# A change to a kernel

A Trainium2 kernel in raw Bass. Each change is traced through the code before it is run; then its result is given, and at the end why.

## The inputs

The reference program's inputs, by name, type and shape:

~~~text
L0_attn_x: float32 [4, 2048, 512]
L0_attn_W_kv_down: float32 [512, 128]
L0_attn_W_k_up: float32 [128, 512]
L0_attn_W_v_up: float32 [128, 512]
L0_attn_W_q: float32 [512, 512]
L0_attn_W_q_rope: float32 [512, 32]
L0_attn_W_k_rope: float32 [128, 32]
L0_attn_W_o: float32 [512, 512]
L0_ffn_W_r: float32 [512, 512]
L0_ffn_W_k: float32 [512, 512]
L0_ffn_W_v: float32 [512, 512]
L0_ffn_mu_r: float32 [512]
L0_ffn_mu_k: float32 [512]
L0_c: float32 [4, 512]
L0_wmod: float32 [512, 3072]
~~~

## The kernel

This version passes the check below. Parts that the changes do not touch are left out, as marked.

~~~python
from contextlib import ExitStack
import concourse.bass as bass
from concourse import mybir
F32 = mybir.dt.float32
F32R = mybir.dt.float32r
ALU = mybir.AluOpType
ACT = mybir.ActivationFunctionType
AX_X = mybir.AxisListType.X
P = 128
NB, T, D = 4, 2048, 512
NH, HD, DR = 16, 32, 32
DC = 128
CH = 512
NCH = NB * T // CH
TCH = T // CH
NC = D // P
TB = CH // P
GH = P // HD
NG = NH // GH
NU = NG * NB
# ... lines 21 to 23 left out
def as_f32(ap):
    return ap.bitcast(F32)
def waits(eng, *pairs):
    pairs = [(sem, v if isinstance(v, int) else eng.snap(v)) for sem, v in pairs]
    for sem, v in pairs:
        eng.wait_ge(sem, v)
def wait_alone(eng, sem, value, mark):
    eng.wait_ge(sem, value)
    eng.sem_inc(mark, 1)
def three_pass(mm, out, stat, mov, first=True, last=True):
    mm(out, stat[0], mov[0], start=first, stop=False)
    mm(out, stat[1], mov[0], start=False, stop=False)
    return mm(out, stat[0], mov[1], start=False, stop=last)
def setup(nc, keep, dram, scratch, prj):
    with ExitStack() as ctx:
        sb = lambda n, s, d: ctx.enter_context(nc.sbuf_tensor("mod_" + n, s, d))
        sem = lambda n: ctx.enter_context(nc.semaphore("mod_" + n))
# ... lines 41 to 45 left out
        graw, gabs, gate = (sb(n, [NB, 2, D], F32) for n in ("graw", "gabs", "gate"))
        ps_col = ctx.enter_context(nc.psum_tensor("mod_ps_col", [P, 4, NC, NB], F32))
        ps_row = ctx.enter_context(nc.psum_tensor("mod_ps_row", [NB, 6, D], F32))
        c_in, w_in = sem("c_in"), [sem(f"w_in{part}") for part in range(6)]
# ... lines 50 to 52 left out
        w_hi, w_lo = sem("w_hi"), sem("w_lo")
# ... lines 54 to 73 left out
        def _(pool):
            pool.memset(keep["ident_f"][:], 0.0).then_inc(fill, 1)
            pool.memset(keep["mask_qk"][:], 0.0).then_inc(fill, 1)
# ... lines 77 to 82 left out
        def _(dve):
# ... lines 84 to 97 left out
            for i, part in enumerate(COLUMN_PARTS):
                dve.wait_ge(row_ready, i + 1)
                dve.tensor_copy(rows[:, i, :], ps_row[:, part, :]).then_inc(rows_ready, 1)
# ... lines 101 to 113 left out
            for i, (raw, (hi, lo)) in enumerate(prj["weights"]):
                dve.wait_ge(w_hi, i + 1)
                dve.tensor_tensor(lo[:], raw[:], as_f32(hi[:]), ALU.subtract).then_inc(w_lo, 1)
        @block.tensor
        def _(pe):
            pe.wait_ge(s_ready, 1)
            for part in COLUMN_PARTS + GATE_PARTS:
                pe.wait_ge(w_in[part], 16)
                for c in range(NC):
                    mm = pe.matmul(ps_row[:, part, :], s_t[:, c, :], wmod[:, c, part * D:(part + 1) * D],
                                   start=(c == 0), stop=(c == NC - 1))
                mm.then_inc(row_ready, 1)
            pe.wait_ge(filled, 2)
            for i in range(4):
                pe.wait_ge(rows_ready, i + 1)
                for c in range(NC):
                    mm = pe.transpose(ps_col[:, i, c, :], rows[:, i, c * P:(c + 1) * P], keep["ident_f"][0:NB, 0:NB])
                mm.then_inc(col_ready, 1)
# ... lines 132 to 135 left out
def load_projection(sp, dram, prj):
    w_in, x_v = prj["w_in"], dram["x"].rearrange("b (t m p) d -> (b t) p m d", m=TB, p=P)
    sp.dma_start(prj["x_sb"][:], x_v[0]).then_inc(prj["x_in"], 16)
    (draw, _), (qrraw, _), (wraw, _), (krraw, _), (upraw, _) = prj["weights"]
    sp.dma_start(draw[:], dram["w_down"].rearrange("(c p) n -> p c n", p=P)).then_inc(w_in, 16)
    qr = dram["w_qr"].rearrange("(c p) n -> p c n", p=P)
    sp.dma_start(qrraw[:, :, 0:DR], qr).then_inc(w_in, 16)
    sp.dma_start(qrraw[:, :, DR:DR + DR // 2], qr[:, :, DR // 2:]).then_inc(w_in, 16)
    sp.dma_start(qrraw[:, :, DR + DR // 2:], qr[:, :, 0:DR // 2]).then_inc(w_in, 16)
    sp.dma_start(wraw[:], dram["w_q"].rearrange("(c p) n -> p c n", p=P)).then_inc(w_in, 16)
    sp.dma_start(krraw[:, 0:DR], dram["w_kr"]).then_inc(w_in, 16)
    sp.dma_start(krraw[:, DR:DR + DR // 2], dram["w_kr"][:, DR // 2:]).then_inc(w_in, 16)
    sp.dma_start(krraw[:, DR + DR // 2:], dram["w_kr"][:, 0:DR // 2]).then_inc(w_in, 16)
    sp.dma_start(upraw[:, 0, :], dram["w_kup"]).then_inc(w_in, 16)
    sp.dma_start(upraw[:, 1, :], dram["w_vup"]).then_inc(w_in, 16)
    sp.dma_start(prj["rot_tab"][:], dram["rope"][0]).then_inc(prj["tab_in"], 16)
def projection_buffers(nc, ctx):
    sb = lambda n, s, d: ctx.enter_context(nc.sbuf_tensor("prj_" + n, s, d))
    pair = lambda n, s: (sb(n + "_hi", s, F32R), sb(n + "_lo", s, F32R))
# ... lines 155 to 158 left out
    for n in ("w_in", "x_in", "tab_in"):
        prj[n] = ctx.enter_context(nc.semaphore("prj_" + n))
    return prj
def projection(nc, keep, dram, scratch, prj, ops):
    with ExitStack() as ctx:
        sb = lambda n, s, d: ctx.enter_context(nc.sbuf_tensor("prj_" + n, s, d))
        sem = lambda n: ctx.enter_context(nc.semaphore("prj_" + n))
        pair = lambda n, s: (sb(n + "_hi", s, F32R), sb(n + "_lo", s, F32R))
        w_down, w_qr, w_q, w_kr, w_up = (w for raw, w in prj["weights"])
        x_sb, rot_tab, x_in, tab_in = (prj[n] for n in ("x_sb", "rot_tab", "x_in", "tab_in"))
# ... lines 169 to 181 left out
        ps_t = ctx.enter_context(nc.psum_tensor("prj_ps_t", [P, NC, CH], F32))
        ps = ctx.enter_context(nc.psum_tensor("prj_ps_proj", [P, 4, CH], F32))
# ... lines 184 to 192 left out
        IDX = {g: i for i, g in enumerate(GRP)}
# ... lines 194 to 203 left out
        sp_mark, dve_mark = sem("sp_mark"), sem("dve_mark")
        block = ctx.enter_context(nc.Block())
        @block.sync
        def _(sp):
            x_v = dram["x"].rearrange("b (t m p) d -> (b t) p m d", m=TB, p=P)
            sp.wait_ge(xn_ready, TB)
            sp.dma_start(x_sb[:], x_v[1]).then_inc(x_in, 16)
# ... lines 211 to 213 left out
            def body(n, load_x, load_tab):
                if load_x:
                    wait_alone(sp, xn_ready, TB * (n + 1) + TB, sp_mark)
                    sp.dma_start(x_sb[:], x_v[n + 2]).then_inc(x_in, 16)
                wait_alone(sp, hi_ready, len(HI) * n + HI["q3"], sp_mark)
                sp.dma_start(to["q_hi"][n], as_f32(q[0][:])).then_inc(st_q, 16)
                wait_alone(sp, *was_taken("q3", n), sp_mark)
                wait_alone(sp, *was_taken("q2", n), sp_mark)
                wait_alone(sp, *was_taken("q1", n), sp_mark)
                wait_alone(sp, *was_taken("q0", n), sp_mark)
                sp.dma_start(to["q_lo"][n], as_f32(q[1][:])).then_inc(st_q, 16)
                wait_alone(sp, rot_hi, 2 * n + 2, sp_mark)
                if load_tab:
                    sp.dma_start(rot_tab[:], dram["rope"][n + 1]).then_inc(tab_in, 16)
                for j in range(2):
                    sp.dma_start(to_r[0][j][n], as_f32(rot[0][:, j, :])).then_inc(st_r, 16)
                wait_alone(sp, rot_lo, 2 * n + 2, sp_mark)
                for j in range(2):
                    sp.dma_start(to_r[1][j][n], as_f32(rot[1][:, j, :])).then_inc(st_r, 16)
                wait_alone(sp, hi_ready, len(HI) * n + HI["k3"], sp_mark)
                sp.dma_start(to["k_hi"][n], as_f32(k[0][:])).then_inc(st_k, 16)
                for g in ("k3", "k2", "k1", "k0"):
                    wait_alone(sp, *was_taken(g, n), sp_mark)
                sp.dma_start(to["k_lo"][n], as_f32(k[1][:])).then_inc(st_k, 16)
                for g in ("v0", "v1", "v2", "v3"):
                    wait_alone(sp, *was_taken(g, n), sp_mark)
# ... lines 240 to 251 left out
        def _(dve):
            for t in taken:
                dve.sem_inc(t, 1)
            def layernorm(n):
                dve.wait_ge(x_in, 16 * n + 16)
                for m in range(TB):
                    dve.bn_stats(stats[:, m, :], x_sb[:, m, :]).then_inc(bn_done, 1)
# ... lines 259 to 263 left out
            def normalise(n, reuse):
# ... lines 265 to 267 left out
                for m in range(TB):
                    dve.tensor_scalar(xn[:, m, :], x_sb[:, m, :], mv[:, m, 0:1], rstd[:, m:m + 1],
                                      ALU.subtract, ALU.mult).then_inc(xn_ready, 1)
            def modulate(n, reuse):
                for c in range(NC):
# ... lines 273 to 275 left out
                    dve.tensor_scalar(h_f[:, c, :], ps_t[:, c, :], keep["mod"][:, 1, c, bass.ds(n, 1)],
                                      keep["mod"][:, 0, c, bass.ds(n, 1)], ALU.mult, ALU.add).then_inc(hf_ready, 1)
# ... lines 278 to 289 left out
            def low_part(g, dst, hi, n, store, per):
# ... lines 291 to 294 left out
                dve.tensor_tensor(dst, ps[:, b, :], as_f32(hi), ALU.subtract).then_inc(taken[b], 1)
# ... lines 296 to 323 left out
        def _(act):
            for s in (st_q, st_k, st_v, st_r):
                act.sem_inc(s, 1)
            def split_h(n, c, reuse):
# ... lines 328 to 330 left out
                act.copy(h[0][:, c, :], h_f[:, c, :]).then_inc(hhi_ready, 1)
            def high_part(g, dst, n, store, per):
# ... lines 333 to 335 left out
                act.copy(dst, ps[:, IDX[g] % 4, :]).then_inc(hi_ready, 1)
            def take_v(m, n):
# ... lines 338 to 340 left out
                act.copy(v_sb[:, :, m, :], ps[:, b, :].rearrange("p (g c) -> p g c", g=NG)).then_inc(taken[b], 1)
            def rotary_high(j, n):
                act.wait_ge(rot_sum, 2 * n + j + 1)
                act.wait_ge(st_r, 64 * n + 1)
                act.copy(rot[0][:, j, :], rot_f[:, j, :]).then_inc(rot_hi, 1)
# ... lines 346 to 370 left out
        def _(pool):
            def inv_std(n):
                pool.wait_ge(veps_done, n + 1)
                pool.tensor_tensor(rstd[:], veps[:], keep["minus_half"][:], ALU.pow).then_inc(rstd_done, 1)
            def low_h(n):
                for c in range(NC):
                    pool.wait_ge(hhi_ready, NC * n + c + 1)
                    pool.tensor_tensor(h[1][:, c, :], h_f[:, c, :], as_f32(h[0][:, c, :]), ALU.subtract).then_inc(hlo_ready, 1)
            def low_rotary(j, n):
                pool.wait_ge(rot_hi, 2 * n + j + 1)
                pool.tensor_tensor(rot[1][:, j, :], rot_f[:, j, :], as_f32(rot[0][:, j, :]), ALU.subtract).then_inc(rot_lo, 1)
# ... lines 382 to 394 left out
        def _(pe):
            mm = pe.matmul
            def transposes(n, reuse):
# ... lines 398 to 400 left out
                for c in range(NC):
                    for m in range(TB):
                        last = pe.transpose(ps_t[:, c, m * P:(m + 1) * P], xn[:, m, c * P:(c + 1) * P], keep["ident_f"][:])
                    last.then_inc(t_ready, 1)
            def over_channels(g, w, lo_col, width, n):
                pe.wait_ge(*bank_free(g, n))
                for c in range(NC):
                    if IDX[g] == 0:
                        pe.wait_ge(hlo_ready, NC * n + c + 1)
                    last = three_pass(mm, ps[0:width, IDX[g] % 4, :],
                                      [a[:, c, lo_col:lo_col + width] for a in w], [a[:, c, :] for a in h],
                                      first=(c == 0), last=(c == NC - 1))
                last.then_inc(grp_ready, 1)
            def from_latent(g, stat, mov, width, n):
                pe.wait_ge(*bank_free(g, n))
                three_pass(mm, ps[0:width, IDX[g] % 4, :], stat, mov).then_inc(grp_ready, 1)
# ... lines 417 to 439 left out
STEPS = [TB * (j + 1) for j in range(TCH)]
FIRST = [sum(STEPS[:j]) for j in range(TCH)]
NSTEP = sum(STEPS)
RING = 5
# ... lines 444 to 446 left out
SHARE_OF = ("TTTT", "GGGGTGGG", "GGGTGGGGTGGG", "GGGTGGGTGGGGTGGG")
# ... lines 448 to 457 left out
def max_pieces(j):
    return [(j, hh, r, kc) for kc in range(j + 1) for hh in range(GH) for r in range(TB)]
def room(s):
    if s == NSTEP:
        return CH // 2
    return step_width(s) * (2 if any(s - FIRST[j] in (2, 3) for j in range(1, TCH)) else 5) // 5
def maximum_plan():
    plan = {t: [] for t in range(NU * NSTEP)}
    early = lambda it: it[-1] == 0
    spans = []
    for u in range(NU):
# ... lines 469 to 471 left out
        else:
            spans += [(u - 1, mine[0] + [it for it in mine[2] if early(it)] + mine[1], range(23, NSTEP + 1)),
                      (u, [it for it in mine[2] if not early(it)] + mine[3], range(2, 22))]
    for u, items, steps in spans:
        seen, done = 0, 0
        for s in steps:
            seen += room(s)
            upto = len(items) * seen // sum(map(room, steps))
            plan[NSTEP * u + s] += items[done:upto]
            done = upto
    for t in range(NU * NSTEP - 1, -1, -1):
        for it in plan[t]:
            if it[2] != "turn" and it[1:] == max_pieces(it[1])[-1]:
                plan[t + 1].append((*it[:2], "turn"))
    return plan
def operands(nc, ctx):
    sb = lambda n, s, d: ctx.enter_context(nc.sbuf_tensor("att_" + n, s, d))
# ... lines 489 to 496 stand in the diff
        return scratch[a][i % NCH][:, None, :].broadcast_to([DR, GH, CH])
    def load_q_a(u, j):
        i = TCH * u + j
        for row, src in ((0, heads["q_hi"][i]), (HD, rotary("qr_hi", i)),
                         (2 * HD, heads["q_hi"][i]), (3 * HD, rotary("qr_hi", i))):
            sp.dma_start(as_f32(ops["q_a"][j][row:row + HD, :, :]), src).then_inc(ops["q_in"][j], 16)
    def load_q_b(u, j):
        i = TCH * u + j
        for row, src in ((0, heads["q_lo"][i]), (HD, rotary("qr_lo", i))):
            sp.dma_start(as_f32(ops["q_b"][j][row:row + HD, :, :]), src).then_inc(ops["qb_in"][j], 16)
    def load_k_a(u, j):
        i = TCH * u + j
        for row, src in ((0, heads["k_hi"][i]), (HD, rotary("kr_hi", i)),
                         (2 * HD, heads["k_lo"][i]), (3 * HD, rotary("kr_lo", i))):
            sp.dma_start(as_f32(ops["k_a"][row:row + HD, :, j * CH:(j + 1) * CH]), src).then_inc(ops["k_in"][j], 16)
    def load_k_b(u, j):
        i = TCH * u + j
        for row, src in ((0, heads["k_hi"][i]), (HD, rotary("kr_hi", i))):
            sp.dma_start(as_f32(k_b[row:row + HD, :, j * CH:(j + 1) * CH]), src).then_inc(kb_in[j], 16)
# ... lines 516 to 532 stand in the diff
        neg_max = sb("neg_max", [GH * TB, TCH, P], F32R)
        rden, *o_sb = (sb(n, [P, CH], F32) for n in ("rden", "o_sb0", "o_sb1"))
        ps_s = [ctx.enter_context(nc.psum_tensor(f"att_ps_s{i}", [P, CH], F32)) for i in range(SBANKS)]
        ps_o = ctx.enter_context(nc.psum_tensor("att_ps_o", [P, CH], F32))
        ps_d = ctx.enter_context(nc.psum_tensor("att_ps_d", [P, CH], F32))
        ps_m = ctx.enter_context(nc.psum_tensor("att_ps_m", [P, MBANKS, CH], F32))
        q_in, k_in, qb_in, v_in = (ops[n] for n in ("q_in", "k_in", "qb_in", "v_in"))
        kb_in = [sem(f"kb_in{j}") for j in range(TCH)]
        m_in = [sem(f"m_in{j}") for j in range(TCH)]
        scores_ready = sem("scores_ready")
# ... lines 543 to 550 left out
        o_stored = sem("o_stored")
# ... lines 552 to 563 left out
        assert NSTEP % RING == 0
# ... lines 565 to 571 left out
        CLOSED = [j for j in range(TCH) if set(SHARE_OF[j]) != {"T"}]
        def denominators_ready(u, j):
            if j not in CLOSED:
                return pv_done, NSTEP * u + FIRST[j] + STEPS[j] + RING
            return den_ready, len(CLOSED) * u + CLOSED.index(j) + 2
        STEP_OF = [(u, j, i) for u in range(NU) for j in range(TCH) for i in range(STEPS[j])]
        CLOSE_AT = {NSTEP * u + FIRST[j] + STEPS[j] - 1 + LAG: (u, j) for u in range(NU) for j in range(TCH)}
# ... lines 579 to 583 left out
        sp_mark, pool_mark = sem("sp_mark"), sem("pool_mark")
        block = ctx.enter_context(nc.Block())
        @block.sync
        def _(sp):
            load_q_a, load_q_b, load_k_a, load_k_b, load_v, (heads, rotary) = operand_loads(sp, scratch, ops, k_b, kb_in)
# ... lines 589 to 591 left out
            def load_k_next(u):
                i = TCH * u
                for row, src in ((0, heads["k_hi"][i]), (HD, rotary("kr_hi", i)),
                                 (2 * HD, heads["k_lo"][i]), (3 * HD, rotary("kr_lo", i))):
                    sp.dma_start(as_f32(k_next[row:row + HD, :, :]), src).then_inc(kn_in, 16)
            def place_max(u, j):
                wait_alone(sp, piece_taken, turned(u, j), sp_mark)
                sp.dma_start(as_f32(q_b[j][2 * HD:2 * HD + 1, :, :]).rearrange("o h (r t) -> o (h r) t", t=P),
                             as_f32(neg_max[:, j, :])).then_inc(m_in[j], 16)
# ... lines 601 to 606 stand in the diff
                if nxt:
# ... lines 608 to 623 stand in the diff
                        wait_alone(sp, scores_ready, GH * (NSTEP * u + FIRST[TCH - 1] + TB * (c + 1)), sp_mark)
                        load_k_a(u + 1, c)
                        load_k_b(u + 1, c)
                        wait_alone(sp, pv_done, NSTEP * u + FIRST[TCH - 1] + TB * (c + 1) + RING, sp_mark)
                        load_v(u + 1, c)
                        if c == 1:
                            place_max(u + 1, 0)
                    wait_alone(sp, scores_ready, GH * (NSTEP * u + NSTEP), sp_mark)
# ... lines 632 to 635 left out
                    wait_alone(sp, pv_done, NSTEP * (u + 1) + RING, sp_mark)
# ... lines 637 to 640 left out
            wait_alone(sp, m_in[0], 16, sp_mark)
# ... lines 642 to 644 left out
            for u in range(NU):
                body(u, u + 1 < NU)
            store_o(NU - 1, TCH - 1)
            sp.wait_ge(o_stored, 16 * NU * TCH)
        @block.scalar
        def _(act):
            act.sem_inc(probs_ready, SBANKS)
            def place_first_max(j):
                act.wait_ge(piece_taken, turned(0, j))
                act.dma_start(as_f32(q_b[j][2 * HD:2 * HD + 1, :, :]).rearrange("o h (r t) -> o (h r) t", t=P),
                              as_f32(neg_max[:, j, :])).then_inc(m_in[j], 16)
            act.sem_inc(o_copied, 1)
            def exponentials(t):
                u, j, i = STEP_OF[t]
                c0 = max(0, i - TB * j) * P
                for hh in range(GH):
                    act.wait_ge(scores_ready, GH * t + hh + 1)
# ... lines 662 to 667 left out
            def take_output(u, j):
                act.wait_ge(pv_done, NSTEP * u + FIRST[j] + STEPS[j] + RING)
                if TCH * u + j >= 2:
                    act.wait_ge(o_stored, 16 * (TCH * u + j - 1))
                act.copy(o_sb[j % 2][:], ps_o[:]).then_inc(o_copied, 1)
# ... lines 673 to 681 left out
        def _(dve):
# ... lines 683 to 685 left out
            def maxima(items):
                for item in items:
# ... lines 688 to 693 left out
                    _, _, hh, r, kc = item
# ... lines 695 to 729 left out
        def _(pool):
            pool.sem_inc(sum_added, len(SHARES))
            pool.sem_inc(den_ready, 1)
            pool.memset(as_f32(k_b[2 * HD:2 * HD + 1, :, :]), 1.0).then_inc(ones_ready, 1)
# ... lines 734 to 738 left out
            def body(u):
                for j in range(TCH):
                    for i in range(STEPS[j]):
                        s = FIRST[j] + i
                        c0 = CH - step_width(s)
                        new = probs[s % RING][:, :, c0:CH]
                        steps = shares.get((j, i), ())
                        if i < TB * j and steps:
                            pool.wait_ge(probs_ready, heads_ready(u, s, GH - 1))
                        if i >= TB * j:
                            wait_alone(pool, probs_ready, heads_ready(u, s, GH - 1), pool_mark)
# ... lines 750 to 752 left out
                        if len(steps) == 2:
                            pool.wait_ge(den_ready, len(CLOSED) * u + CLOSED.index(j) + 1)
                            pool.tensor_tensor(sum_g[:], probs[(FIRST[j] + steps[0]) % RING][:], new, ALU.add).then_inc(sum_added, 1)
                        elif steps:
                            pool.wait_ge(sum_added, summed(u, j, i) - 1)
                            pool.tensor_tensor(sum_g[:, :, c0:CH], sum_g[:, :, c0:CH], new, ALU.add).then_inc(sum_added, 1)
# ... lines 759 to 761 left out
        def _(pe):
            mm = pe.matmul
# ... lines 764 to 766 left out
            def maximum(item):
# ... lines 768 to 772 left out
                if item[2] == "turn":
                    pe.wait_ge(max_ready, LAST.index((u, *max_pieces(j)[-1])) + 1)
                    pe.transpose(ps_m[0:GH * TB, bank, 0:P], row_max[:, j, :], keep["ident_f"][:]).then_inc(piece_ready, 1)
                    return
                _, _, hh, r, kc = item
                if hh == 0 and r == 0:
# ... lines 779 to 785 left out
                keys = k_next[:, hh, 0:width] if from_next(item) else k_a[:, hh, kc * CH:kc * CH + width]
                mm(ps_m[:, bank, 0:width], q_a[j][:, hh, r * P:(r + 1) * P], keys, start=True, stop=True).then_inc(piece_ready, 1)
            def scores(u, j, i, hh):
                s = FIRST[j] + i
                at = GH * (NSTEP * u + s) + hh
                bank = at % SBANKS
                c0 = max(0, i - TB * j) * P
                need = [(probs_ready, at + 1)]
                if i == 0 and hh == 0:
                    need += [(qb_in[j], 2 * 16 * (u + 1)), (m_in[j], 16 * u + 16)]
                if i == TB * j and hh == 0:
                    need += [(k_in[j], loads(u)), (kb_in[j], 2 * 16 * (u + 1))]
# ... lines 798 to 804 stand in the diff
                    last = mm(out[hh * HD:(hh + 1) * HD, c0:CH], stat(hh), mov[:, hh, c0:CH],
                              start=start, stop=stop, skip_group_check=True)
                return last
            ones = lambda hh: keep["ones32"][:]
            def weighted_values(u, j, i):
                s = FIRST[j] + i
                c0 = max(0, i - TB * j) * P
                if i >= TB * j:
                    pe.wait_ge(cleared, future_cleared(u, j, i))
                else:
                    pe.wait_ge(probs_ready, heads_ready(u, s, GH - 1))
# ... lines 816 to 819 left out
                last = over_keys(ps_o, lambda hh: v[:, i // TB, i % TB, hh * HD:(hh + 1) * HD], probs[s % RING],
                                 start=(i == 0), stop=(i == STEPS[j] - 1), c0=c0)
                if SHARE_OF[j][i] == "T":
                    first = i == SHARE_OF[j].index("T")
                    if first:
                        pe.wait_ge(den_taken, TCH * u + j + 1)
                    last = over_keys(ps_d, ones, probs[s % RING], start=first,
                                     stop=(j not in CLOSED and i == STEPS[j] - 1), c0=c0)
                last.then_inc(pv_done, 1)
            def close_denominators(u, j):
                if "T" not in SHARE_OF[j]:
                    pe.wait_ge(den_taken, TCH * u + j + 1)
                pe.wait_ge(sum_added, summed(u, j, SHARE_OF[j].rindex("G")))
                last = over_keys(ps_d, ones, sum_g, start=("T" not in SHARE_OF[j]), stop=True)
                last.then_inc(den_ready, 1)
# ... lines 835 to 837 left out
            for t in range(NU * NSTEP + LAG):
                parts = [lambda hh=hh: scores(*STEP_OF[t], hh) for hh in range(GH) if t < NU * NSTEP]
                if t > LAG and t % 2 == 1:
                    parts.append(lambda: [weighted_values(*STEP_OF[due]) for due in (t - LAG - 1, t - LAG)])
                items = PLAN.get(t, [])
                for n, part in enumerate(parts):
                    part()
                    for it in items[len(items) * n // len(parts):len(items) * (n + 1) // len(parts)]:
# ... lines 846 to 862 stand in the diff
        mv = sb("mv", [P, TB, 2], F32)
        veps = sb("veps", [P, TB], F32)
        rstd = sb("rstd", [P, TB], F32)
# ... lines 866 to 883 stand in the diff
        x1_ready, x1_copied = sem("x1_ready"), sem("x1_copied")
        bn_done, mv_done, veps_done, rstd_done = sem("bn_done"), sem("mv_done"), sem("veps_done"), sem("rstd_done")
        xn_ready, t_ready, h2_ready, carry_ready = sem("xn_ready"), sem("t_ready"), sem("h2_ready"), sem("carry_ready")
        diff_ready = sem("diff_ready")
        mix_ready, mix_hi, mix_lo = ([sem(f"{a}_{g}") for g in "rk"] for a in ("mix_ready", "mix_hi", "mix_lo"))
# ... lines 889 to 891 left out
        IDX = {g: i for i, g in enumerate(GRP)}
# ... lines 893 to 903 left out
            return (taken[m], 1) if isinstance(n, int) and n == 0 else was_taken(f"o{m}", n - 1)
        dve_mark, pool_mark, sp_mark = sem("dve_mark"), sem("pool_mark"), sem("sp_mark")
        block = ctx.enter_context(nc.Block())
        @block.sync
        def _(sp):
# ... lines 909 to 928 stand in the diff
                if ahead:
                    wait_alone(sp, att_lo, NG * (n + 2), sp_mark)
                    sp.dma_start(att_f[:], att_v[n + 2]).then_inc(att_in, 16)
                    wait_alone(sp, x1_ready, TB * (n + 2), sp_mark)
                    sp.dma_start(x_sb[:], x_v[n + 2]).then_inc(x_in, 16)
                wait_alone(sp, y_ready, TB * n + TB + 1, sp_mark)
                sp.dma_start(y_v[n], x1_kept[:]).then_inc(y_stored, 16)
            with sp.Fori(0, NCH - 2) as n:
                body(n, True)
            body(NCH - 2, False)
            body(NCH - 1, False)
            sp.wait_ge(y_stored, 16 * NCH + 1)
        @block.vector
        def _(dve):
# ... lines 943 to 956 stand in the diff
            def layernorm(n):
                for m in range(TB):
                    dve.wait_ge(x1_ready, TB * n + m + 1)
                    dve.bn_stats(stats[:, m, :], x1[:, m, :]).then_inc(bn_done, 1)
                wait_alone(dve, bn_done, TB * n + TB, dve_mark)
# ... lines 962 to 965 left out
            def normalise(n):
                dve.wait_ge(rstd_done, n + 1)
                for m in range(TB):
                    dve.tensor_scalar(xn[:, m, :], x1[:, m, :], mv[:, m, 0:1], rstd[:, m:m + 1],
                                      ALU.subtract, ALU.mult).then_inc(xn_ready, 1)
            def carry(n, reuse):
                if reuse:
                    dve.wait_ge(h2_ready, NC * n)
                dve.wait_ge(carry_ready, n + 1)
                dve.tensor_scalar(h2[:, :, 0:1], h2[:, :, CH:CH + 1], keep["carry_flag"][:, bass.ds(n, 1)], None,
                                  ALU.mult).then_inc(carry_ready, 1)
                dve.wait_ge(carry_ready, n + 2)
            def modulate(n, c):
                dve.wait_ge(t_ready, NC * n + c + 1)
                dve.tensor_scalar(h2[:, c, 1:1 + CH], ps_t[:, c, :], keep["mod"][:, 3, c, bass.ds(n, 1)],
                                  keep["mod"][:, 2, c, bass.ds(n, 1)], ALU.mult, ALU.add).then_inc(h2_ready, 1)
            def shift(n, c):
# ... lines 983 to 985 left out
                dve.tensor_tensor(diff[:, c, :], h2[:, c, 1:1 + CH], h2[:, c, 0:CH], ALU.subtract).then_inc(diff_ready, 1)
# ... lines 987 to 993 left out
            def mix_low(n, c, j):
                dst = (mix_r, mix_k)[j]
                dve.wait_ge(mix_hi[j], NC * n + c + 1)
                dve.tensor_tensor(dst[1][:, c, :], mix_f[:, c % 2, j, :], as_f32(dst[0][:, c, :]),
                                  ALU.subtract).then_inc(mix_lo[j], 1)
# ... lines 999 to 1021 left out
            def value_out(n, m):
                dve.wait_ge(*ready(f"v{m}", n))
                dve.wait_ge(gate_ready, TB * n + m + 1)
                dve.tensor_tensor(gate_r[:, m, :], ps[:, m, :], gate_r[:, m, :], ALU.mult).then_inc(taken[m], 1)
            def body(n, nxt):
                if nxt:
                    attention_out(n + 1)
# ... lines 1029 to 1031 left out
                    if m == 1 and nxt:
                        normalise(n + 1)
                if nxt:
                    carry(n + 1, True)
                    token_shift(n + 1, lambda m: value_out(n, m))
# ... lines 1037 to 1052 stand in the diff
            body(NCH - 1, False)
        @block.scalar
        def _(act):
            act.sem_inc(y_stored, 1)
            def split_attention(n):
                act.wait_ge(att_in, 16 * n + 16)
                for g in range(NG):
                    act.copy(att[0][:, g, :], att_f[:, g, :]).then_inc(att_hi, 1)
            def mix_high(n, j):
                dst = (mix_r, mix_k)[j]
                for c in range(NC):
                    act.wait_ge(mix_ready[j], NC * n + c + 1)
                    act.copy(dst[0][:, c, :], mix_f[:, c % 2, j, :]).then_inc(mix_hi[j], 1)
            def keep_x1(n):
                act.wait_ge(y_stored, 16 * n + 1)
                for m in range(TB):
                    act.wait_ge(x1_ready, TB * n + m + 1)
                    act.copy(x1_kept[:, m, :], x1[:, m, :]).then_inc(x1_copied, 1)
            def key_high(n, m):
                act.wait_ge(actf_ready, NC * n + m + 1)
                act.copy(kact[0][:, m, :], act_f[:, m % 2, :]).then_inc(act_hi, 1)
            def body(n, nxt, after):
                for m in range(TB):
                    act.wait_ge(*ready(f"r{m}", n))
                    act.wait_ge(y_ready, TB * n + 1)
                    act.activation(gate_r[:, m, :], ps[:, m, :], ACT.Sigmoid).then_inc(taken[m], 1)
# ... lines 1079 to 1084 left out
                    key_high(n, m)
                if nxt:
                    mix_high(n + 1, 0)
                    if after:
                        act.wait_ge(*ready("v3", n))
# ... lines 1090 to 1097 stand in the diff
            mix_high(0, 0)
            act.wait_ge(grp_ready, 4)
            split_attention(1)
            mix_high(0, 1)
            with act.Fori(0, NCH - 2) as n:
                body(n, True, True)
            body(NCH - 2, True, False)
# ... lines 1105 to 1114 stand in the diff
                    pool.wait_ge(*o_taken(m, n))
                    pool.tensor_tensor(x1[:, m, :], x1[:, m, :], x_sb[:, m, :], ALU.add).then_inc(x1_ready, 1)
            def inv_std(n):
                pool.wait_ge(veps_done, n + 1)
                pool.tensor_tensor(rstd[:], veps[:], keep["minus_half"][:], ALU.pow).then_inc(rstd_done, 1)
            def body(n, nxt, after):
                b = n // TCH
                for m in range(TB):
                    wait_alone(pool, *was_taken(f"r{m}", n), pool_mark)
                    pool.tensor_tensor(gate_r[:, m, :], gate_r[:, m, :],
                                       gate[:, bass.ds(b, 1), 1, :].rearrange("p o d -> p (o d)"), ALU.mult).then_inc(gate_ready, 1)
# ... lines 1126 to 1128 left out
                for m in range(NC):
                    pool.wait_ge(act_hi, NC * n + m + 1)
                    pool.tensor_tensor(kact[1][:, m, :], act_f[:, m % 2, :], as_f32(kact[0][:, m, :]), ALU.subtract).then_inc(act_lo, 1)
                for m in range(TB):
                    pool.wait_ge(*was_taken(f"v{m}", n))
                    pool.wait_ge(x1_copied, TB * n + m + 2)
# ... lines 1135 to 1145 stand in the diff
            body(NCH - 1, False, False)
        @block.tensor
        def _(pe):
            mm = pe.matmul
            def token_rows(g, act_pair, w, m, n, low_ready):
                pe.wait_ge(*bank_free(g, n))
                for c in range(NC):
                    if m == 0:
                        pe.wait_ge(low_ready, NC * n + c + 1)
# ... lines 1155 to 1166 stand in the diff
            def transposes(n, reuse):
                pe.wait_ge(xn_ready, TB * n + TB)
                if reuse:
                    pe.wait_ge(h2_ready, NC * n)
                for c in range(NC):
                    for m in range(TB):
                        last = pe.transpose(ps_t[:, c, m * P:(m + 1) * P], xn[:, m, c * P:(c + 1) * P], keep["ident_f"][:])
                    last.then_inc(t_ready, 1)
            def keys(m, n):
                pe.wait_ge(*bank_free(f"k{m}", n))
                for c in range(NC):
                    last = three_pass(mm, ps[:, m, :], [a[:, c, m * P:(m + 1) * P] for a in w_k],
                                      [a[:, c, :] for a in mix_k], first=(c == 0), last=(c == NC - 1))
                last.then_inc(grp_ready, 1)
            def body(n, nxt):
                for m in range(TB):
                    token_rows(f"r{m}", mix_r, w_r, m, n, mix_lo[0])
                if nxt:
                    attention_out(n + 1, True)
                pe.wait_ge(mix_lo[1], NC * (n + 1))
                for m in range(NC):
                    keys(m, n)
                if nxt:
# ... lines 1190 to 1207 stand in the diff
            body(NCH - 1, False)
def rope_table():
    import numpy as np
    inv_freq = (np.float32(1.0) / np.float32(10000.0) ** (np.arange(0, DR, 2, dtype=np.float32) / np.float32(DR))).astype(np.float32)
    angle = np.outer(np.arange(T, dtype=np.float32), inv_freq).astype(np.float32).T
# ... lines 1213 to 1215 left out
    return np.ascontiguousarray(np.tile(chunks, (NB, 1, 1)))
def adaln_block(nc, dram, out):
    def scratch_of(name, shape):
        return nc.dram_tensor(name, shape, F32, kind="Internal").ap()
    slots = NG * NCH
    scratch = {a: scratch_of("s_" + a, (slots, P, CH)) for a in ("q_hi", "q_lo", "k_hi", "k_lo", "o")}
    scratch["v"] = scratch_of("s_v", (slots, P, TB, P))
    scratch["gate"] = scratch_of("s_gate", (NB, 2, D))
    for a in ("qr_hi", "qr_lo", "kr_hi", "kr_lo"):
        scratch[a] = scratch_of("s_" + a, (NCH, DR, CH))
    with ExitStack() as ctx:
        sb = lambda n, s, d: ctx.enter_context(nc.sbuf_tensor(n, s, d))
        keep = {
            "ident_f": sb("ident_f", [P, P], F32),
            "mask_qk": sb("mask_qk", [P, CH], F32),
            "ones32": sb("ones32", [P, HD], F32), "minus_half": sb("minus_half", [P, TB], F32),
# ... lines 1232 to 1245 stand in the diff
    "w_r": "L0_ffn_W_r", "w_k": "L0_ffn_W_k", "w_v": "L0_ffn_W_v", "mu_r": "L0_ffn_mu_r", "mu_k": "L0_ffn_mu_k",
    "c": "L0_c", "wmod": "L0_wmod",
}
def kernel(**inputs):
    import numpy as _np
# ... lines 1251 to 1254 left out
    arrays, dram = {}, {}
    for short, name in _INS.items():
        a = _np.ascontiguousarray(inputs[name])
        arrays[f"in_{short}_dram"] = a
        dram[short] = nc.dram_tensor(f"in_{short}_dram", a.shape, _mybir.dt.from_np(a.dtype), kind="ExternalInput").ap()
    table = rope_table()
    arrays["rope_dram"] = table
    dram["rope"] = nc.dram_tensor("rope_dram", table.shape, _mybir.dt.float32, kind="ExternalInput").ap()
    out = nc.dram_tensor("out_dram", (NB, T, D), _mybir.dt.float32, kind="ExternalOutput").ap()
    adaln_block(nc, dram, out)
    r = _run(nc, [arrays], core_ids=[0])
    return r.results[0]["out_dram"]
~~~

## The check

Each version is built for the chip and then run in the instruction-level simulator with its race detector on. The run must end, and the outputs must be finite and agree with the reference within bounds. A version can fail by a data race, a semaphore race, a deadlock, NaN or inf, wrong values, a read of memory that it has not written, or a refusal by the build. The simulator fills memory that was never written with NaN and refuses most reads of bytes that still belong to an earlier tile.

## Change 1, to the kernel above

~~~diff
--- before.py
+++ after.py
@@ -489,8 +489,19 @@
     sems = lambda n: [ctx.enter_context(nc.semaphore(f"att_{n}{j}")) for j in range(TCH)]
     return {"k_a": sb("k_a", [P, GH, T], F32R), "v": sb("v", [P, TCH, TB, P], F32),
             "q_a": [sb(f"q_a{j}", [P, GH, CH], F32R) for j in range(2)],
-            "q_b": [sb("q_b0", [2 * HD + 1, GH, CH], F32R)],
+            "q_b": [sb("q_b0", [P, GH, CH], F32R)],
             "q_in": sems("q_in"), "k_in": sems("k_in"), "qb_in": sems("qb_in"), "v_in": sems("v_in")}
+def raw_views(nc):
+    with ExitStack() as ctx:
+        ctx.enter_context(nc.sbuf_tensor("under_raw", [P, GH * T + TCH * TB * P], F32))
+        names = ("w_o", "w_r", "w_v", "w_k", "att")
+        return {n: ctx.enter_context(nc.sbuf_tensor("raw_" + n, [P, NC, D], F32)) for n in names}
+def late_operands(nc, ctx, ops):
+    sb = lambda n: ctx.enter_context(nc.sbuf_tensor("att_" + n, [P, GH, CH], F32R))
+    ops["q_a"].append(sb("q_a2"))
+    ops["k_next"] = sb("k_next")
+    ops["w_in"] = [ctx.enter_context(nc.semaphore(f"ffn_w_in_{a}")) for a in "orkv"]
+    ops["att_in"] = ctx.enter_context(nc.semaphore("ffn_att_in"))
 def operand_loads(sp, scratch, ops, k_b=None, kb_in=None):
     heads = {a: scratch[a].rearrange("n (h r) t -> n r h t", h=GH) for a in ("q_hi", "q_lo", "k_hi", "k_lo")}
     def rotary(a, i):
@@ -516,17 +527,17 @@
     def load_v(u, j):
         sp.dma_start(ops["v"][:, j, :, :], scratch["v"][TCH * u + j]).then_inc(ops["v_in"][j], 16)
     return load_q_a, load_q_b, load_k_a, load_k_b, load_v, (heads, rotary)
-def attention(nc, keep, scratch, ops):
+def attention(nc, keep, scratch, ops, dram):
     with ExitStack() as ctx:
         sb = lambda n, s, d: ctx.enter_context(nc.sbuf_tensor("att_" + n, s, d))
         sem = lambda n: ctx.enter_context(nc.semaphore("att_" + n))
         k_a, v = ops["k_a"], ops["v"]
         k_b = sb("k_b", [2 * HD + 1, GH, T], F32R)
-        ops["q_a"] += [sb(f"q_a{j}", [P, GH, CH], F32R) for j in range(2, TCH)]
+        ops["q_a"].append(sb("q_a3", [P, GH, CH], F32R))
         ops["q_b"] += [sb(f"q_b{j}", [2 * HD + 1, GH, CH], F32R) for j in range(1, TCH)]
         q_a, q_b = ops["q_a"], ops["q_b"]
         probs = [sb(f"probs{i}", [P, GH, CH], F32) for i in range(RING)]
-        k_next = sb("k_next", [P, GH, CH], F32R)
+        k_next = ops["k_next"]
         sum_g = sb("sum_g", [P, GH, CH], F32)
         piece_max = sb("piece_max", [P, TCH, GH * TB, TCH], F32)
         row_max = sb("row_max", [P, TCH, GH * TB], F32)
@@ -601,6 +612,18 @@
             def store_o(u, j):
                 wait_alone(sp, o_ready, TCH * u + j + 2, sp_mark)
                 sp.dma_start(scratch["o"][TCH * u + j], o_sb[j % 2][:]).then_inc(o_stored, 16)
+            def load_weight(i):
+                name = ("w_o", "w_r", "w_k", "w_v")[i]
+                sp.dma_start(ops["raw"][name][:], dram[name].rearrange("(c p) n -> p c n", p=P)).then_inc(ops["w_in"][i], 16)
+            def load_for_last_stage(j):
+                wait_alone(sp, scores_ready, GH * (NSTEP * (NU - 1) + FIRST[j] + STEPS[j]), sp_mark)
+                if j == 0:
+                    wait_alone(sp, o_stored, 16 * (TCH * (NU - 2)), sp_mark)
+                    sp.dma_start(ops["raw"]["att"][:], scratch["o"].rearrange("(g n) p t -> n p g t", g=NG)[0]).then_inc(ops["att_in"], 16)
+                    load_weight(0)
+                    load_weight(3)
+                else:
+                    load_weight(j)
             def body(u, nxt):
                 if u:
                     store_o(u - 1, TCH - 1)
@@ -608,16 +631,22 @@
                     load_k_next(u + 1)
                     wait_alone(sp, scores_ready, GH * (NSTEP * u + STEPS[0]), sp_mark)
                     load_q(u + 1, 0)
+                else:
+                    load_for_last_stage(0)
                 store_o(u, 0)
                 place_max(u, 2)
                 if nxt:
                     wait_alone(sp, scores_ready, GH * (NSTEP * u + FIRST[1] + STEPS[1]), sp_mark)
                     load_q(u + 1, 1)
+                else:
+                    load_for_last_stage(1)
                 store_o(u, 1)
                 place_max(u, 3)
                 if nxt:
                     wait_alone(sp, scores_ready, GH * (NSTEP * u + FIRST[2] + STEPS[2]), sp_mark)
                     load_q(u + 1, 2)
+                else:
+                    load_for_last_stage(2)
                 store_o(u, 2)
                 if nxt:
                     for c in range(TCH - 1):
@@ -798,7 +827,7 @@
                 waits(pe, *need)
                 out = ps_s[bank]
                 mm(out[:, c0:CH], k_a[:, hh, i * P:(i + 1) * P], q_a[j][:, hh, c0:CH], start=True, stop=False)
-                last = mm(out[:, c0:CH], k_b[:, hh, i * P:(i + 1) * P], q_b[j][:, hh, c0:CH], start=False, stop=True)
+                last = mm(out[:, c0:CH], k_b[:, hh, i * P:(i + 1) * P], q_b[j][0:2 * HD + 1, hh, c0:CH], start=False, stop=True)
                 last.then_inc(scores_ready, 1)
             def over_keys(out, stat, mov, start, stop, c0=0):
                 for hh in range(GH):
@@ -846,17 +875,19 @@
                         maximum(it)
                 if t in CLOSE_AT and CLOSE_AT[t][1] in CLOSED:
                     close_denominators(*CLOSE_AT[t])
-def feedforward(nc, keep, dram, scratch, out):
+def feedforward(nc, keep, dram, scratch, out, ops):
     with ExitStack() as ctx:
         sb = lambda n, s, d: ctx.enter_context(nc.sbuf_tensor("ffn_" + n, s, d))
         sem = lambda n: ctx.enter_context(nc.semaphore("ffn_" + n))
         pair = lambda n, s: (sb(n + "_hi", s, F32R), sb(n + "_lo", s, F32R))
-        w_o, w_r, w_k, w_v = (pair(n, [P, NC, D]) for n in ("w_o", "w_r", "w_k", "w_v"))
+        w_o, w_r = ([ops["k_a"][:, k, :].rearrange("p (c n) -> p c n", c=NC) for k in two] for two in ((0, 1), (2, 3)))
+        w_k = ops["k_next"], sb("w_k_lo", [P, NC, D], F32R)
+        w_v = pair("w_v", [P, NC, D])
         mu = sb("mu", [P, 2, NC], F32)
         gate = sb("gate", [P, NB, 2, D], F32)
         att_f = sb("att_f", [P, NG, CH], F32)
         att = pair("att", [P, NG, CH])
-        x_sb = sb("x_sb", [P, TB, D], F32)
+        x_sb = ops["v"].rearrange("p a b c -> p (a b c)").rearrange("p (m d) -> p m d", m=TB)
         x1 = sb("x1", [P, TB, D], F32)
         x1_kept = sb("x1_kept", [P, TB, D], F32)
         stats = sb("stats", [P, TB, 6], F32)
@@ -866,18 +897,20 @@
         h2 = sb("h2", [P, NC, 1 + CH], F32)
         diff = sb("diff", [P, NC, CH], F32)
         mix_f = sb("mix_f", [P, 2, 2, CH], F32)
-        mix_r, mix_k = pair("mix_r", [P, NC, CH]), pair("mix_k", [P, NC, CH])
+        mix_r, mix_k = (ops["q_a"][0], ops["q_a"][1]), (ops["q_a"][2], ops["q_b"][0])
         gate_r = sb("gate_r", [P, TB, D], F32)
         relu = sb("relu", [P, 2, CH], F32)
         act_f = sb("act_f", [P, 2, CH], F32)
         ps_t = ctx.enter_context(nc.psum_tensor("ffn_ps_t2", [P, NC, CH], F32))
         ps = ctx.enter_context(nc.psum_tensor("ffn_ps_ffn", [P, 4, CH], F32))
         xn = diff
-        w_raw = (diff, x1, x1_kept, gate_r)
+        w_raw = [ops["raw"][n] for n in ("w_o", "w_r", "w_k", "w_v")]
+        first_att = ops["raw"]["att"]
         kact = att
-        w_in = [sem(f"w_in_{a}") for a in "orkv"]
+        w_in, att_in = ops["w_in"], ops["att_in"]
         w_turned, w_hi, w_lo, mu_in, gate_in = (sem(n) for n in ("w_turned", "w_hi", "w_lo", "mu_in", "gate_in"))
-        att_in, x_in, y_stored = sem("att_in"), sem("x_in"), sem("y_stored")
+        wo_hi, wo_lo = sem("wo_hi"), sem("wo_lo")
+        x_in, y_stored = sem("x_in"), sem("y_stored")
         att_hi, att_lo = sem("att_hi"), sem("att_lo")
         grp_ready = sem("grp_ready")
         taken = [sem(f"taken{s}") for s in range(4)]
@@ -909,20 +942,15 @@
             x_v = dram["x"].rearrange("b (t m p) d -> (b t) p m d", m=TB, p=P)
             y_v = out.rearrange("b (t m p) d -> (b t) p m d", m=TB, p=P)
             att_v = scratch["o"].rearrange("(g n) p t -> n p g t", g=NG)
-            def load_weight(i):
-                name = ("w_o", "w_r", "w_k", "w_v")[i]
-                sp.dma_start(w_raw[i][:], dram[name].rearrange("(c p) n -> p c n", p=P)).then_inc(w_in[i], 16)
-            load_weight(1)
-            load_weight(0)
-            sp.dma_start(att_f[:], att_v[0]).then_inc(att_in, 16)
-            load_weight(2)
+            def load_gate(b):
+                sp.dma_start(gate[:, b:b + 1, :, :], scratch["gate"][None, b:b + 1].broadcast_to([P, 1, 2, D])).then_inc(gate_in, 16)
+            load_gate(0)
             sp.dma_start(x_sb[:], x_v[0]).then_inc(x_in, 16)
-            sp.dma_start(gate[:], scratch["gate"][None].broadcast_to([P, NB, 2, D])).then_inc(gate_in, 16)
-            load_weight(3)
             sp.dma_start(mu[:, 0, :], dram["mu_r"].rearrange("(c p) -> p c", p=P), allow_slow_non_contiguous=True).then_inc(mu_in, 16)
             sp.dma_start(mu[:, 1, :], dram["mu_k"].rearrange("(c p) -> p c", p=P), allow_slow_non_contiguous=True).then_inc(mu_in, 16)
-            sp.wait_ge(att_lo, NG)
             sp.dma_start(att_f[:], att_v[1]).then_inc(att_in, 16)
+            for b in range(1, NB):
+                load_gate(b)
             sp.wait_ge(x1_ready, TB)
             sp.dma_start(x_sb[:], x_v[1]).then_inc(x_in, 16)
             def body(n, ahead):
@@ -943,14 +971,17 @@
             dve.sem_inc(x1_copied, 1)
             dve.sem_inc(y_ready, 1)
             dve.memset(h2[:], 0.0).then_inc(carry_ready, 1)
+            def output_weight_low(c):
+                dve.wait_ge(wo_hi, c + 1)
+                dve.tensor_tensor(w_o[1][:, c, :], w_raw[0][:, c, :], as_f32(w_o[0][:, c, :]), ALU.subtract).then_inc(wo_lo, 1)
             def weight_low(i):
                 w = (w_o, w_r, w_k, w_v)[i]
-                dve.wait_ge(w_hi, i + 1)
-                dve.tensor_tensor(w[1][:], ps_t[:] if i else w_raw[0][:], as_f32(w[0][:]), ALU.subtract).then_inc(w_lo, 1)
-            def attention_out(n):
+                dve.wait_ge(w_hi, i)
+                dve.tensor_tensor(w[1][:], ps_t[:], as_f32(w[0][:]), ALU.subtract).then_inc(w_lo, 1)
+            def attention_out(n, part=range(TB)):
                 b = n // TCH
                 dve.wait_ge(x1_copied, TB * n + 1)
-                for m in range(TB):
+                for m in part:
                     dve.wait_ge(*o_ready(m, n))
                     dve.tensor_tensor(x1[:, m, :], ps[:, m, :], gate[:, bass.ds(b, 1), 0, :].rearrange("p o d -> p (o d)"),
                                       ALU.mult).then_inc(taken[m], 1)
@@ -1037,16 +1068,19 @@
                 else:
                     for m in range(TB):
                         value_out(n, m)
-            weight_low(0)
+            for c in range(NC):
+                output_weight_low(c)
             weight_low(1)
+            dve.wait_ge(gate_in, 16)
+            attention_out(0, range(0, 2))
             weight_low(2)
-            dve.wait_ge(gate_in, 16)
-            attention_out(0)
+            attention_out(0, range(2, TB))
             layernorm(0)
             weight_low(3)
             normalise(0)
             carry(0, False)
             dve.wait_ge(mu_in, 32)
+            dve.wait_ge(gate_in, 16 * NB)
             token_shift(0, lambda m: None)
             with dve.Fori(0, NCH - 1) as n:
                 body(n, True)
@@ -1090,8 +1124,11 @@
                         split_attention(n + 2)
                     mix_high(n + 1, 1)
             act.wait_ge(w_in[0], 16)
-            act.copy(w_o[0][:], w_raw[0][:]).then_inc(w_hi, 1)
-            split_attention(0)
+            act.wait_ge(att_in, 16)
+            for g in range(NG):
+                act.copy(att[0][:, g, :], first_att[:, g, :]).then_inc(att_hi, 1)
+                act.copy(w_o[0][:, g, :], w_raw[0][:, g, :]).then_inc(wo_hi, 1)
+            act.wait_ge(att_lo, NG)
             for i, w in enumerate((w_r, w_k, w_v)):
                 act.wait_ge(w_turned, NC * (i + 1))
                 act.copy(w[0][:], ps_t[:]).then_inc(w_hi, 1)
@@ -1105,10 +1142,10 @@
             body(NCH - 1, False, False)
         @block.gpsimd
         def _(pool):
-            def low_attention(n):
+            def low_attention(n, src=att_f):
                 for g in range(NG):
                     pool.wait_ge(att_hi, NG * n + g + 1)
-                    pool.tensor_tensor(att[1][:, g, :], att_f[:, g, :], as_f32(att[0][:, g, :]), ALU.subtract).then_inc(att_lo, 1)
+                    pool.tensor_tensor(att[1][:, g, :], src[:, g, :], as_f32(att[0][:, g, :]), ALU.subtract).then_inc(att_lo, 1)
             def residual(n):
                 for m in range(TB):
                     pool.wait_ge(x_in, 16 * n + 16)
@@ -1135,11 +1172,11 @@
                     pool.tensor_tensor(x1_kept[:, m, :], x1_kept[:, m, :], gate_r[:, m, :], ALU.add).then_inc(y_ready, 1)
                 if after:
                     low_attention(n + 2)
-            pool.wait_ge(gate_in, 16)
-            low_attention(0)
+            low_attention(0, first_att)
             residual(0)
             inv_std(0)
             low_attention(1)
+            pool.wait_ge(gate_in, 16 * NB)
             with pool.Fori(0, NCH - 2) as n:
                 body(n, True, True)
             body(NCH - 2, True, False)
@@ -1155,12 +1192,16 @@
                     last = three_pass(mm, ps[:, m, :], [a[:, c, m * P:(m + 1) * P] for a in act_pair],
                                       [a[:, c, :] for a in w], first=(c == 0), last=(c == NC - 1))
                 last.then_inc(grp_ready, 1)
-            def attention_out(n, reuse):
-                pe.wait_ge(att_lo, NG * n + NG)
-                for m in range(TB):
+            def attention_out(n, reuse, part=range(TB)):
+                if reuse:
+                    pe.wait_ge(att_lo, NG * n + NG)
+                for m in part:
                     if reuse:
                         pe.wait_ge(*bank_free(f"o{m}", n - 1))
                     for c in range(NG):
+                        if not reuse and m == 0:
+                            pe.wait_ge(att_lo, c + 1)
+                            pe.wait_ge(wo_lo, c + 1)
                         last = three_pass(mm, ps[:, m, :], [a[:, c, m * P:(m + 1) * P] for a in att],
                                           [a[:, c, :] for a in w_o], first=(c == 0), last=(c == NG - 1))
                     last.then_inc(grp_ready, 1)
@@ -1190,18 +1231,20 @@
                     transposes(n + 1, True)
                 for m in range(TB):
                     token_rows(f"v{m}", kact, w_v, m, n, act_lo)
-            for i in (1, 2, 3):
-                if i == 3:
-                    pe.wait_ge(w_lo, 1)
-                    attention_out(0, False)
+            def turn_weight(i):
                 pe.wait_ge(w_in[i], 16)
                 if i > 1:
-                    pe.wait_ge(w_lo, i)
+                    pe.wait_ge(w_lo, i - 1)
                 for c in range(NC):
                     for m in range(NC):
                         last = pe.transpose(ps_t[:, c, m * P:(m + 1) * P], w_raw[i][:, m, c * P:(c + 1) * P], keep["ident_f"][:])
                     last.then_inc(w_turned, 1)
-            pe.wait_ge(w_lo, 4)
+            turn_weight(1)
+            attention_out(0, False, range(0, 2))
+            turn_weight(2)
+            attention_out(0, False, range(2, TB))
+            turn_weight(3)
+            pe.wait_ge(w_lo, 3)
             transposes(0, False)
             with pe.Fori(0, NCH - 1) as n:
                 body(n, True)
@@ -1232,14 +1275,17 @@
             "carry_flag": sb("carry_flag", [P, NCH], F32),
             "mod": sb("mod", [P, 4, NC, NCH], F32),
         }
+        raw = raw_views(nc)
         with ExitStack() as held:
             ops = operands(nc, held)
             with ExitStack() as first:
                 prj = projection_buffers(nc, first)
                 setup(nc, keep, dram, scratch, prj)
                 projection(nc, keep, dram, scratch, prj, ops)
-            attention(nc, keep, scratch, ops)
-        feedforward(nc, keep, dram, scratch, out)
+            late_operands(nc, held, ops)
+            ops["raw"] = raw
+            attention(nc, keep, scratch, ops, dram)
+            feedforward(nc, keep, dram, scratch, out, ops)
 _INS = {
     "x": "L0_attn_x", "w_down": "L0_attn_W_kv_down", "w_kup": "L0_attn_W_k_up", "w_vup": "L0_attn_W_v_up",
     "w_q": "L0_attn_W_q", "w_qr": "L0_attn_W_q_rope", "w_kr": "L0_attn_W_k_rope", "w_o": "L0_attn_W_o",
~~~

### Trace

1. Inventory, in diff order.
 - `operands`: `q_b0` grows from 65 to 128 partitions. `raw_views` makes five F32 handles above a 40 KiB spacer and releases them. `late_operands` adds `q_a2`, `k_next`, four `w_in` semaphores and `att_in`.
 - `attention`: takes `dram`; `q_a2` and `k_next` move.
 - SP in attention: `load_weight`, `load_for_last_stage` for the last unit.
 - `scores`: moving operand sliced to `0:2 * HD + 1`.
 - `feedforward` buffers: `w_o`, `w_r` in `k_a`; `w_k[0]` in `k_next`; `x_sb` in `v`; `mix_r`, `mix_k` in `q_a0..2` and `q_b0`; `w_raw` and `first_att` are raw handles; `wo_hi`, `wo_lo` are new.
 - SP in feedforward: weight loads go, gate comes in four DMAs, the `att_lo` wait goes.
 - DVE, ACT, Pool, PE prologues: `output_weight_low`, `part`, renumbered `w_hi`/`w_lo`, `turn_weight`.
 - Caller: raw views first, `feedforward` inside `held`.

2. Where do the raw handles lie? The spacer is `GH * T + TCH * TB * P` = 8192 + 2048 = 10240 floats, 40 KiB. `operands` allocates `k_a` (4·2048·4 = 32 KiB), `v` (8 KiB), `q_a0`, `q_a1`, `q_b0` (8 KiB each), from the same base. So raw `w_o` = `q_a0`, `w_r` = `q_a1`, `w_v` = `q_b0`. After `first` closes, `q_a2` and `k_next` follow: raw `w_k` = `q_a2`, raw `att` = `k_next`. The name order `("w_o", "w_r", "w_v", "w_k", "att")` fits exactly, given stack allocation. A handle used after its context closes is an address; its bytes stay reserved by `held` until feedforward ends.

3. Space. In attention the same buffers exist, and a tensor with fewer partitions already takes its bytes on all 128, so `q_b0` costs nothing more. Feedforward drops `w_o`, `w_r`, `w_k_hi` (40 KiB), `x_sb` (8) and both mix pairs (32), 80 KiB in all. It now sits on `k_a` 32 + `v` 8 + `q_a0..2` 24 + `q_b0` 8 + `k_next` 8 = 80 KiB. Nothing is gained or lost.

4. Do the early loads overwrite operands still in use? STEPS are 4, 8, 12, 16, NSTEP = 40. In unit 15, `load_for_last_stage(0)` waits for `scores_ready` 4·(600 + 4) = 2416, so every score with `q_a0` and `q_b0` is done. Maxima over `q_a0` precede those scores, since `m_in[0]` is needed first; the Trainium skill states that matmuls start and complete in program order. It then writes `att` (`k_next`), `w_o` (`q_a0`) and index 3, `w_v` (`q_b0`). Index 1 is `w_r` into `q_a1` after step 12; index 2 is `w_k` into `q_a2` after step 24. Each write lands on the chunk just finished.

5. Is `k_next` free in unit 15? The plan puts unit u's `mine[0]`, early `mine[2]` and `mine[1]` in steps 23 to 40 of unit u−1. The definition of `from_next` is left out; but the printed `load_k_next(u + 1)` overwrites `k_next` at the head of unit u, before step 4's wait. The new write comes later than that in unit 15, and no `load_k_next` follows. This place holds.

6. Does the first attention chunk exist in DRAM then? `"(g n) p t -> n p g t"` at n = 0 takes slots 0, 16, 32, 48. Slot 48 is the 49th store. The wait is `16 * (TCH * (NU - 2))` = 896, 56 stores. Could later stores supply the count? `store_o(14, 3)`, the 60th store, was issued before, and its copy waited for `16 * (59 - 1)` = 928. At each step at most one store beyond the count is in flight, so a missing store 49 would be eleven stores behind. Ordered.

7. Can SP deadlock in unit 15? The order is `store_o(14,3)`, scores to step 4, `store_o(15,0)`, `place_max(15,2)`, scores to step 12, and so on. The j = 0 scores do not need `place_max(15,2)`, and the j = 1 scores do not need `place_max(15,3)`. These waits stand at the points where `load_q` stands for other units.

8. Overlaps inside feedforward. `first_att` shares bytes with `w_k[0]`. Readers are ACT's four copies and Pool's `low_attention(0, first_att)`; the write is ACT's `act.copy(w[0][:], ps_t[:])` for `w_k`, after `act.wait_ge(att_lo, NG)`, which Pool's four subtractions meet. Closed by that line.
 Raw `w_o` shares with `mix_r[0]`: DVE's `output_weight_low` reads it before `token_shift(0, …)` gives `mix_ready`, on which `mix_high` waits. Raw `w_r` (`mix_r[1]`), `w_k` (`mix_k[0]`) and `w_v` (`mix_k[1]`) are read by PE transposes; ACT waits `w_turned` 4, 8, 12, then DVE `w_hi` 1, 2, 3, all before any mix write.

9. Prologue counts. `weight_low(i)` waits `w_hi` ≥ i, and ACT gives 1, 2, 3 for r, k, v. `turn_weight(2)` waits `w_lo` ≥ 1, `turn_weight(3)` ≥ 2, transposes ≥ 3; so `ps_t` is rewritten only after DVE's read, itself after ACT's. PE in `attention_out(0, …)` waits `att_lo` and `wo_lo` c + 1 at m = 0 for c = 0..3; m = 1, 2, 3 come after value 4 on the same engine. `grp_ready` reaches 4 over the two parts, so `split_attention(1)` overwrites `att[0]` after all reads.

10. Circular wait? PE: turn 1, o0 and o1, turn 2, o2 and o3, turn 3. DVE: the four wo lows, low 1, out 0 and 1, low 2, out 2 and 3, layernorm, low 3. ACT: att/wo copies, `att_lo` 4, r, k, v. Turn 2 needs low 1, low 2 needs turn 2, turn 3 needs low 2. Layernorm needs Pool's residual, which needs x and the four takes, already given. No cycle.

11. `att_in`: 16 from attention, 32 from `att_f` chunk 1, and `split_attention(1)` waits 32. The dropped `sp.wait_ge(att_lo, NG)` guarded `att_f` against its chunk-0 readers, and these now read `first_att`. `x_sb` on `v` is written only after attention's block.

12. `gate_in`: four DMAs share it, and `dve.wait_ge(gate_in, 16)` runs while gates 1 to 3 may be in flight. The Trainium skill's DMA page warns that later DMAs' early engine increments can fill such a count. On the chip this is loose. For the check, `take_output` is informative: it waits `16 * (TCH * u + j - 1)` while the next store, on the same SP queue and semaphore, may be in flight, with no printed line ordering them. That is the same shape in the kernel known to pass. It does not prove the gate wait safe, and it remains the main doubt. The bytes of gates 1 to 3 are read only after `16 * NB` on DVE and Pool.

13. Operands. `k_a[:, k, :]` split as 4 × 512 keeps dim 0 as partitions. ACT and DVE write F32R tensors as before; the transposes read F32 raw data with `ident_f`. The sliced `q_b[j][0:65]` matches `k_b`'s 65 partitions. The broadcast gate source and destination are both [P, 1, 2, D].

14. Weighing. No certain fault was found. The riskiest new access is the load of raw `att` over `k_next` and its later overwrite as `w_k[0]`, closed by the `scores_ready` wait and by `act.wait_ge(att_lo, NG)`. What remains is the shared `gate_in` count, a possible semaphore race, and the use of released handles. The forecast is that it passes.

Verdict before the run: it passes the check (chance of passing: 77 in 100).

### Result

The version failed with a semaphore race.

~~~text
SemaphoreRace: DVE (I-35884) waits for semaphore $198 ffn_gate_in >= 16, which can be met by SP (I-35814) (incremented it to 16) and also by SP (I-35821) (incremented it to 64): on hardware the wait may pass after either.
~~~

## Trying a fix

Step 12's doubt is the fault: `ffn_gate_in >= 16` counts gate 0 (I-35814), but gate 3 (I-35821, to 64) is unordered. SP must wait before gates 1 to 3. `att_in` lost the same ordering with `att_lo`; 896 on `o_stored` likewise leaves four issued stores uncounted.

~~~diff
--- before.py
+++ after.py
@@ -619,5 +619,5 @@
                 wait_alone(sp, scores_ready, GH * (NSTEP * (NU - 1) + FIRST[j] + STEPS[j]), sp_mark)
                 if j == 0:
-                    wait_alone(sp, o_stored, 16 * (TCH * (NU - 2)), sp_mark)
+                    wait_alone(sp, o_stored, 16 * (TCH * (NU - 1)), sp_mark)
                     sp.dma_start(ops["raw"]["att"][:], scratch["o"].rearrange("(g n) p t -> n p g t", g=NG)[0]).then_inc(ops["att_in"], 16)
                     load_weight(0)
@@ -949,5 +949,7 @@
             sp.dma_start(mu[:, 0, :], dram["mu_r"].rearrange("(c p) -> p c", p=P), allow_slow_non_contiguous=True).then_inc(mu_in, 16)
             sp.dma_start(mu[:, 1, :], dram["mu_k"].rearrange("(c p) -> p c", p=P), allow_slow_non_contiguous=True).then_inc(mu_in, 16)
+            sp.wait_ge(att_in, 16)
             sp.dma_start(att_f[:], att_v[1]).then_inc(att_in, 16)
+            sp.wait_ge(gate_in, 16)
             for b in range(1, NB):
                 load_gate(b)
~~~

Gates 1 to 3 and attention chunk 1 are now issued after the increments that the waits for 16 count. The wait for 960 covers all 60 stores issued by then, ending with `store_o(14, 3)`, so it can be met. No semaphore or buffer is added, and the final counts stay 64 and 32. The remaining risk is a hidden race over reused bytes or left-out lines; passing is likely. Chance of passing: 79 in 100.

The patched version passed the check.

The run confirms that the gate race is gone; the att_in and `o_stored` hunks were not run alone and stay unproven, and the patched version was not run on a chip. The gate wait cures the fault but gives up the overlap of gate 0 with gates 1 to 3. "SP must wait" is too strong: a second semaphore would do. "The final counts stay 64 and 32" is wrong for `att_in`, which reaches 256. `take_output` keeps its doubt.

## Why change 1 failed

Unless the waiting engine already knows the DMA complete, a wait below the total of its semaphore identifies it only if the others' increments are ordered after the wait or after the increments it counts. Being issued later on the same queue does not supply this. The Trainium skill's DMA page gives the reason: each participating engine posts its own +1. With sixteen engines, four that had each finished all four loads would already make the awaited count, while twelve had landed nothing of gate 0. On a chip the output could then be wrong; this was not run.

Before the change one DMA loaded the whole gate, so the awaited count was its full total.

The trace in hindsight. Step 12 found the very wait, cited the page's warning, called it loose on the chip, and then set it aside because `take_output` has "the same shape in the kernel known to pass". No ordering of the gate DMAs was shown. The producers of `o_ready`, which could order the stores, are not all printed, so the likeness was unproved. Printed SP code settles the gate: between `load_gate(0)` and the loop stand only DMA starts, no wait. Step 14 then weighed a fault that follows from the code as a mere doubt.

Step 11 also passed too quickly over `act.wait_ge(att_in, 16)`, whose second producer is the load of `att_v[1]`: it showed the buffer free, not the increments ordered. There, `sp.wait_ge(o_stored, 16 * NU * TCH)` at the end of attention likely orders them already: stores issued after the first load likely run on all sixteen engines, and an engine's increment lands after that engine's earlier writes. The patched version adds a wait there all the same.

Step 6 also wrote "Ordered" too soon, because it treated the count as if whole stores finished in turn. The 59 stores issued before the 60th give 944 increments, and the wait for 928 leaves sixteen of them open. One engine that lags from store 49 to store 59 would withhold only eleven, so these counts on `o_stored` do not by themselves show that store 49 had landed; other waits may order it. The patched wait for 960 counts every store issued by then and needs no such argument. The patched version keeps the released handles that step 14 doubted, and it passes.

To carry over. When one DMA is split into several on one semaphore, check every wait below the new total: unless the later DMAs are held back until that wait has passed or until the increments it counts have landed, give the part awaited early its own semaphore.
